# A change to a kernel

A Trainium2 kernel in raw Bass. Each change is traced through the code before it is run; then its result is given, and at the end why.

## The inputs

From the reference program:

~~~python
kernel_name = 'mk_adj_preln_d4_adj_512_2d96b9'
~~~

The reference program's inputs, by name, type and shape:

~~~text
x: float32 [3327, 512]
adj: int32 [3327, 3327]
L0_gnn_W_self: float32 [512, 512]
L0_gnn_b_self: float32 [512]
L0_gnn_W_nb: float32 [512, 512]
L0_gnn_b_nb: float32 [512]
L0_gnn_W_comb: float32 [1024, 512]
L0_gnn_b_comb: float32 [512]
L1_gnn_W: float32 [8, 512, 64]
L1_gnn_a: float32 [8, 128]
L2_gnn_W: float32 [4, 128, 128]
L2_gnn_a: float32 [4, 256]
L3_gnn_W: float32 [512, 512]
L3_gnn_a1: float32 [512]
L3_gnn_a2: float32 [512]
~~~

## The kernel

This version passes the check below. Parts that the changes do not touch are left out, as marked.

~~~python
import concourse.bass as bass
from concourse import mybir
from contextlib import ExitStack
N, D, P = 3327, 512, 128
NT = 26
NEG = -9000000000000000.0
HEADS = [1, 8, 4, 1]
FP32 = mybir.dt.float32
I32 = mybir.dt.int32
ALU = mybir.AluOpType
ACT = mybir.ActivationFunctionType
AX = mybir.AxisListType
class Turns:
    def __init__(self, nc, ctx, name):
        self.sems = {(e, n): ctx.enter_context(nc.semaphore(f"{name}_{e}{n}")) for e in ENGINES for n in (1, 16)}
        self.items = []
        self.last = None
    def turn(self, engine, fn, amount=1):
        item = {"engine": engine, "fn": fn, "amount": amount, "wait": None, "to": None}
        if self.last is not None:
            n = self.last["amount"]
            self.last["to"] = item["wait"] = self.sems[engine, n]
        self.items.append(item)
        self.last = item
    def dma(self, fn):
        self.turn("sync", fn, 16)
    def loop(self, count, body):
        self.turn("sync", None)
        outer, self.items = self.items, []
        start = {"engine": "sync", "fn": None, "amount": 1, "wait": None, "to": None}
        self.items.append(start)
        self.last = start
        body()
        self.turn("sync", None)
        inner, self.items = self.items, outer
        self.items.append({"engine": "loop", "count": count, "items": inner})
        after = {"engine": "sync", "fn": None, "amount": 1, "wait": None, "to": None}
        self.items.append(after)
        self.last = after
    def emit(self, e, name, items=None, i=None):
        for item in self.items if items is None else items:
            if item["engine"] == "loop":
                if any(x["engine"] == name for x in item["items"]):
                    with e.Fori(0, item["count"]) as k:
                        self.emit(e, name, item["items"], k)
                continue
            if item["engine"] != name:
                continue
            if item["wait"] is not None:
                e.wait_ge(item["wait"], 16 if item["wait"] is self.sems[name, 16] else 1)
                e.sem_clear(item["wait"])
            last = item["fn"](e, i) if item["fn"] else None
            if item["to"] is not None:
                if last is None:
                    e.sem_inc(item["to"], 1)
                else:
                    last.then_inc(item["to"], item["amount"])
ENGINES = ["sync", "tensor", "vector", "scalar", "gpsimd"]
def rsqrt_steps(y, var, hv, t):
    guess = float(0x5F3759DF - (1 << 30) - (1 << 22))
    yield lambda e: e.tensor_scalar(hv, var, 1e-5, -0.5, ALU.add, ALU.mult)
    yield lambda e: e.tensor_scalar(y.bitcast(I32), hv.bitcast(I32), -0.5, guess, ALU.mult, ALU.add)
    for _ in range(3):
        yield lambda e: e.tensor_scalar(t, hv, y, y, ALU.mult, ALU.mult)
        yield lambda e: e.tensor_scalar(y, t, 1.5, y, ALU.add, ALU.mult)
def chain_prep(T, nc, g, dr):
    ident, A, B, C, ps = g["ident"], g["wa"], g["wb"], g["wc"], g["ps"]
    WE, row, pr = g["WE"], g["brow"], g["ps2"]
    def rows(x):
        return x.rearrange("(k p) o -> p k o", p=P)
    def transposed(dst, src):
        for k in range(4):
            def tr(e, i, k=k):
                for c in range(4):
                    last = e.transpose(ps[:, c * P:(c + 1) * P], src[:, c, k * P:(k + 1) * P], ident)
# ... lines 76 to 78 left out
    for which, (w, b, half) in enumerate([("W_nb", "b_nb", 1), ("W_self", "b_self", 0)]):
        T.dma(lambda e, i, w=w: e.dma_start(A, rows(dr[w])))
        T.dma(lambda e, i, half=half: e.dma_start(B, rows(dr["W_comb"][half * D:(half + 1) * D, :])))
        T.dma(lambda e, i, b=b: e.dma_start(g["bcol"], dr[b].rearrange("(k p) -> p k", p=P), allow_slow_non_contiguous=True))
        transposed(C, A)
        for k in range(4):
            def mm(e, i, k=k):
                for c in range(4):
                    last = e.matmul(ps, C[:, c, k * P:(k + 1) * P], B[:, c, :], start=c == 0, stop=c == 3)
# ... lines 88 to 90 left out
        T.dma(lambda e, i, which=which: e.dma_start(dr["PW"][which], A.rearrange("p k o -> p (k o)")))
        def mb(e, i, which=which):
            for c in range(4):
                last = e.matmul(pr[0:1, :], g["bcol"][:, c:c + 1], B[:, c, :],
                                start=which == 0 and c == 0, stop=which == 1 and c == 3)
            return last
        T.turn("tensor", mb)
    T.dma(lambda e, i: e.dma_start(row[0:1, 1, :], dr["b_comb"].rearrange("(a n) -> a n", a=1)))
    T.turn("vector", lambda e, i: e.tensor_tensor(row[0:1, 0, :], pr[0:1, :], row[0:1, 1, :], ALU.add))
    T.dma(lambda e, i: e.dma_start(dr["PB"], row[0:1, 0, :]))
    def scores(l):
        F = D // HEADS[l]
        for s in range(2):
            if l < 3:
                src = dr[f"a{l}"][:, s * F:(s + 1) * F].rearrange("(q h) o -> q h o", q=1)
                dst = row[0:1, 0, :].rearrange("q (h o) -> q h o", o=F)
            else:
                src, dst = dr[f"a3{s}"].rearrange("(q o) -> q o", q=1), row[0:1, 0, :]
            T.dma(lambda e, i, src=src, dst=dst: e.dma_start(dst, src))
            T.turn("tensor", lambda e, i: e.matmul(ps, g["ones"][0:1, :], row[0:1, 0, :], start=True, stop=True))
# ... lines 111 to 117 stand in the diff
        T.dma(lambda e, i, h=h: e.dma_start(A[:, :, h * 64:(h + 1) * 64],
                                            dr["W1"][h].rearrange("(k p) o -> p k o", p=P)))
    scores(1)
    T.dma(lambda e, i: e.dma_start(B[:, :, 0:P], dr["W2"].rearrange("h p o -> p h o")))
    parts = [[(0, 1), (1, -1), (2, -1), (3, -1)], [(1, 1), (0, 1), (3, -1), (2, 1)],
             [(2, 1), (3, 1), (0, 1), (1, -1)], [(3, 1), (2, -1), (1, 1), (0, 1)]]
    for q in range(4):
        for b in range(4):
            c, sign = parts[q][b]
            dst = A[:, b, :].rearrange("p (h q o) -> p h q o", h=4, q=4)[:, :, q, :]
            T.turn("vector", lambda e, i, dst=dst, c=c, sign=sign: e.tensor_scalar(
                dst, B[:, :, c * 32:(c + 1) * 32], float(sign), None, ALU.mult))
    scores(2)
    T.dma(lambda e, i: e.dma_start(B, rows(dr["W3"])))
    transposed(A, B)
    scores(3)
def chain_dense(T, nc, g, dr):
    f = g["f"]
    ident, ps, ps2, ps3 = g["ident"], g["ps"], g["ps2"], g["ps3"]
    WE = g["WE"]
    hT = f(0, 4 * N).rearrange("p (k n) -> p k n", n=N)
    WH = f(13312, 26 * D).rearrange("p (t o) -> p t o", o=D)
    base = 13312 * 2
    DB, U = f(base, N), f(base + 3328, N)
    ADJ = f(base + 6656, N).bitcast(I32)
    V = f(base + 9984, N)
    PT = f(base + 13312, NT * P).rearrange("p (t i) -> p t i", i=P)
# ... lines 145 to 148 left out
    XT, YT, VT, H, HT, BI = (f(b2 + D * k, D) for k in range(6))
    W = f(b2 + 3328, 4 * D).rearrange("p (k o) -> p k o", k=4)
    W2 = f(b2 + 3328 + 4 * D, 4 * D).rearrange("p (k o) -> p k o", k=4)
    st = g["small"]
    WDB = f(x0, 4 * P).rearrange("p (k i) -> p k i", i=P)
    def at(e, i):
# ... lines 155 to 171 left out
    for l in range(4):
        NH, F = HEADS[l], D // HEADS[l]
        T.dma(lambda e, i, l=l: e.dma_start(W.rearrange("p k o -> p (k o)"), dr["PW"][0 if l == 0 else l + 1]))
# ... lines 175 to 179 left out
        def nodes(l=l, NH=NH):
# ... lines 181 to 187 left out
            def tr(e, i):
                for k in range(4):
                    last = e.transpose(ps[:, k * P:(k + 1) * P], H[:, k * P:(k + 1) * P], ident)
                return last
            T.turn("tensor", tr)
            T.turn("vector", lambda e, i: e.tensor_copy(HT, ps))
            for k in range(4):
                T.dma(lambda e, i, k=k: e.dma_start(dr["HT"][k, :, at(e, i)], HT[:, k * P:(k + 1) * P]))
            def product(w, n, to):
                def mm(e, i):
                    for k in range(4):
                        last = e.matmul(ps[:, 0:n], HT[:, k * P:(k + 1) * P], w(k), start=k == 0, stop=k == 3)
                    return last
                T.turn("tensor", mm)
            product(lambda k: W[:, k, :], D, None)
            T.turn("vector", lambda e, i: e.tensor_copy(YT, ps))
            T.dma(lambda e, i: e.dma_start(dr["WH"][at(e, i), :], YT))
            if l == 0:
                product(lambda k: W2[:, k, :], D, None)
# ... lines 207 to 213 stand in the diff
        for k in range(4):
            T.dma(lambda e, i, k=k: e.dma_start(hT[:, k, :], dr["HT"][k, :, 0:N]))
        T.dma(lambda e, i: e.dma_start(WH[:, 0:NT - 1, :], dr["WH"][0:(NT - 1) * P, :].rearrange("(t p) o -> p t o", p=P)))
        T.dma(lambda e, i: e.dma_start(WH[0:N - (NT - 1) * P, NT - 1, :], dr["WH"][(NT - 1) * P:N, :]))
# ... lines 218 to 224 stand in the diff
                        for k in range(4):
                            last = e.matmul(ps[:, 0:n], WDB[:, k, :], hT[:, k, j:j + n], start=k == 0, stop=k == 3)
                        return last
                    T.turn("tensor", db)
                    T.turn("vector", lambda e, i, j=j, n=n: e.tensor_copy(DB[:, j:j + n], ps[:, 0:n]))
            def rows(l=l, h=h, F=F):
                T.dma(lambda e, i: e.dma_start(ADJ, dr["adj"][at(e, i), :]))
                if l == 0:
                    T.turn("vector", lambda e, i: e.tensor_scalar(U, ADJ, 0.0, None, ALU.is_gt))
                    T.turn("vector", lambda e, i: e.tensor_reduce(st[:, 10:11], U, AX.X, ALU.add))
                    T.turn("vector", lambda e, i: e.tensor_scalar(st[:, 10:11], st[:, 10:11], 1.0, None, ALU.max))
                else:
                    T.dma(lambda e, i: e.dma_start(st[:, 15:16], dr["S"][at(e, i), h:h + 1], allow_slow_non_contiguous=True))
                    T.turn("vector", lambda e, i: e.tensor_scalar(U, DB, st[:, 15:16], None, ALU.add))
                    T.turn("vector", lambda e, i: e.scalar_tensor_tensor(U, U, 0.2, U, ALU.mult, ALU.max))
                    if l < 3:
                        T.turn("vector", lambda e, i: e.scalar_tensor_tensor(U, ADJ, 0.0, U, ALU.is_gt, ALU.mult))
                        T.turn("vector", lambda e, i: e.tensor_scalar(V, ADJ, 0.0, NEG, ALU.is_le, ALU.mult))
                    else:
                        T.turn("vector", lambda e, i: e.scalar_tensor_tensor(U, ADJ, 0.0, U, ALU.not_equal, ALU.mult))
                        T.turn("vector", lambda e, i: e.tensor_scalar(V, ADJ, 0.0, NEG, ALU.is_equal, ALU.mult))
                    T.turn("vector", lambda e, i: e.tensor_tensor(U, U, V, ALU.add))
                    T.turn("vector", lambda e, i: e.tensor_reduce(st[:, 11:12], U, AX.X, ALU.max))
                    T.turn("vector", lambda e, i: e.tensor_scalar(st[:, 11:12], st[:, 11:12], -1.0, None, ALU.mult))
                    T.turn("scalar", lambda e, i: e.activation(U, U, ACT.Exp, bias=st[:, 11:12], accum_out=st[:, 10:11]))
                T.turn("vector", lambda e, i: e.reciprocal(st[:, 12:13], st[:, 10:11]))
                for c in range(0, NT, 4):
                    js = [(j, min(P, N - j * P)) for j in range(c, min(c + 4, NT))]
                    def tr(e, i, js=js, c=c):
                        for j, n in js:
                            last = e.transpose(ps[0:n, (j - c) * P:(j - c + 1) * P], U[:, j * P:j * P + n], ident)
                        return last
                    T.turn("tensor", tr)
                    full = [j for j, n in js if n == P]
                    T.turn("vector", lambda e, i, c=c, m=len(full): e.tensor_copy(
                        PT[:, c:c + m, :], ps[:, 0:m * P].rearrange("p (t i) -> p t i", i=P)))
                    for j, n in js[len(full):]:
                        T.turn("vector", lambda e, i, j=j, n=n, c=c: e.tensor_copy(
                            PT[0:n, j, :], ps[0:n, (j - c) * P:(j - c + 1) * P]))
                def mm(e, i):
                    for j in range(NT):
                        n = min(P, N - j * P)
                        last = e.matmul(ps2[:, 0:F], PT[0:n, j, :], WH[0:n, j, h * F:(h + 1) * F],
                                        start=j == 0, stop=j == NT - 1)
                    return last
                T.turn("tensor", mm)
                T.turn("vector", lambda e, i: e.tensor_scalar(V[:, 0:F], ps2[:, 0:F], st[:, 12:13], None, ALU.mult))
# ... lines 272 to 277 stand in the diff
def program(nc, ins, out):
    dr = {k: ins[v] for k, v in _W.items()}
    dr.update(x=ins["x"], adj=ins["adj"], out=out)
    with ExitStack() as ctx:
        def scratch(name, shape):
            return nc.dram_tensor(name, shape, FP32, kind="Internal").ap()
        dr["PW"] = scratch("PW", [5, P, 4 * D])
        dr["PB"] = scratch("PB", [1, D])
        dr["XS"] = scratch("XS", [3, N, D])
        dr["Y"] = scratch("Y", [N, D])
        dr["V"] = scratch("V", [N, D])
# ... lines 289 to 297 stand in the diff
        g = {"f": f, "arena_words": words, "ident": misc[:, 0:128], "ones": misc[:, 128:256],
             "WE": misc[:, 256:448].rearrange("p (l k h) -> p l k h", l=3, k=4),
# ... lines 300 to 318 stand in the diff
    import concourse.bacc as _bacc
    from concourse import mybir as _mybir
    from concourse.bass_utils import run_bass_kernel_spmd as _run
    nc = _bacc.Bacc("TRN2", target_bir_lowering=False, num_devices=1)
    arrays, args = {}, {}
    for name in _INS:
        a = _np.ascontiguousarray(inputs[name])
        arrays[f"in_{name}"] = a
        args[name] = nc.dram_tensor(f"in_{name}", a.shape, _mybir.dt.from_np(a.dtype), kind="ExternalInput").ap()
    out = nc.dram_tensor("out_0", (N, D), _mybir.dt.float32, kind="ExternalOutput").ap()
    program(nc, args, out)
    r = _run(nc, [arrays], core_ids=[0])
    return r.results[0]["out_0"]
~~~

## The check

Each version is built for the chip and then run in the instruction-level simulator with its race detector on. The run must end, and the outputs must be finite and agree with the reference within bounds. A version can fail by a data race, a semaphore race, a deadlock, NaN or inf, wrong values, a read of memory that it has not written, or a refusal by the build. The simulator fills memory that was never written with NaN and refuses most reads of bytes that still belong to an earlier tile.

## Change 1, to the kernel above

~~~diff
--- before.py
+++ after.py
@@ -111,7 +111,7 @@
             for k in range(4):
                 T.turn("vector", lambda e, i, k=k: e.tensor_tensor(C[:, k, :], A[:, k, :], ps, ALU.mult))
             T.turn("vector", lambda e, i, s=s: e.tensor_reduce(
-                WE[:, l - 1, :, s * 8:s * 8 + HEADS[l]],
+                WE[:, l - 1, :, 8 - s * 8:8 - s * 8 + HEADS[l]],
                 C.rearrange("p k (h o) -> p k h o", o=F), AX.X, ALU.add))
         T.dma(lambda e, i: e.dma_start(dr["PW"][l + 1], A.rearrange("p k o -> p (k o)")))
     for h in range(8):
@@ -207,7 +207,7 @@
                 T.turn("vector", lambda e, i: e.tensor_tensor(YT, ps, BI, ALU.add))
                 T.dma(lambda e, i: e.dma_start(dr["V"][at(e, i), :], YT))
             else:
-                product(lambda k: WE[:, l - 1, k, 0:NH], NH, None)
+                product(lambda k: WE[:, l - 1, k, 8:8 + NH], NH, None)
                 T.turn("vector", lambda e, i: e.tensor_copy(st[:, 16:16 + NH], ps[:, 0:NH]))
                 T.dma(lambda e, i: e.dma_start(dr["S"][at(e, i), 0:NH], st[:, 16:16 + NH], allow_slow_non_contiguous=True))
         T.loop(NT, nodes)
@@ -218,7 +218,7 @@
         for h in range(NH):
             if l:
                 T.turn("vector", lambda e, i, l=l, h=h: e.tensor_copy(
-                    WDB, WE[:, l - 1, :, 8 + h:9 + h].broadcast_to([P, 4, P])))
+                    WDB, WE[:, l - 1, :, h:h + 1].broadcast_to([P, 4, P])))
                 for j in range(0, N, D):
                     n = min(D, N - j)
                     def db(e, i, j=j, n=n):
@@ -272,6 +272,527 @@
                 T.dma(lambda e, i: e.dma_start(dr["Y"][at(e, i), h * F:(h + 1) * F], V[:, 0:F]))
             T.loop(NT, rows)
     T.loop(NT, lambda: add_layer(4, dr["out"]))
+BF16 = mybir.dt.bfloat16
+FP16 = mybir.dt.float16
+U32 = mybir.dt.uint32
+NC = 5
+NK = 16
+SEG = 416
+NSEG = 8
+ROW = 520
+FAR = 4096.0
+class Queues:
+    def __init__(self, nc, ctx):
+        self.nc, self.ctx = nc, ctx
+        self.sem = {e: ctx.enter_context(nc.semaphore(f"q_{e}")) for e in ENGINES[1:]}
+        self.count = dict.fromkeys(self.sem, 0)
+        self.slots = {}
+        self.marks = {}
+        self.items = {e: [] for e in ENGINES}
+    def op(self, engine, fn, key=None):
+        if key is not None:
+            self.count[engine] += 1
+            assert key not in self.marks, key
+            self.marks[key] = (self.sem[engine], self.count[engine])
+        self.items[engine].append((fn, self.sem[engine] if key is not None else None, 1))
+    def dma(self, engine, fn, slot, key):
+        if slot not in self.slots:
+            self.slots[slot] = [self.ctx.enter_context(self.nc.semaphore(f"d_{slot}")), 0]
+        s = self.slots[slot]
+        s[1] += 16
+        self.marks[key] = (s[0], s[1])
+        self.items[engine].append((fn, s[0], 16))
+    def wait(self, engine, *keys):
+        for key in keys:
+            self.items[engine].append((None, key, 0))
+    def emit(self, e, name):
+        met = {}
+        for fn, x, n in self.items[name]:
+            if fn is None:
+                sem, value = self.marks[x]
+                if met.get(id(sem), 0) < value:
+                    met[id(sem)] = value
+                    e.wait_ge(sem, value)
+            else:
+                last = fn(e)
+                if x is not None:
+                    last.then_inc(x, n)
+def sparse(Q, nc, g, dr):
+    f, psum = g["f"], g["psum"]
+    ident, WE = g["ident"], g["WE"]
+    V, S, T, G, SP = "vector", "scalar", "tensor", "gpsimd", "sync"
+    at = [0]
+    def take(n, shape=None, dt=None):
+        v = f(at[0], n)
+        at[0] += n
+        if dt is not None:
+            v = v.bitcast(dt)
+        return v if shape is None else v.rearrange(shape[0], **shape[1])
+    X = take(NT * D, ("p (t o) -> p t o", dict(o=D)))
+    Sb = take(NT * 320, ("p (t c i) -> p t c i", dict(c=NC, i=P)), BF16)
+    STb = take(NT * 320, ("p (t e) -> p t e", dict(t=NT)), BF16)
+    WL = [take(4 * D, ("p (k o) -> p k o", dict(k=4))) for _ in range(2)]
+    K1 = take(NT * 40, ("p (t c k) -> p t c k", dict(c=NC, k=NK)), BF16)
+    IDX = take(NT * 6, ("p (t c) -> p t c", dict(c=6)), U32)
+    SM = take(2 * NT * 16, ("p (a t h) -> p a t h", dict(a=2, h=16)))
+    R = take(NT * 18, ("p (t c) -> p t c", dict(c=18)))
+    NEGM = take(NT * NK, ("p (t k) -> p t k", dict(k=NK)))
+    DEG, END, FL, RDEG, HS = take(NT), take(NT), take(NT), take(NT), take(4 * NT, ("p (k t) -> p k t", dict(k=4)))
+    UPPER = take(P)
+    I128, K16, EC, ROWID = take(P), take(NK), take(NC), take(1)
+    hsum, mrow = take(4), take(ROW)
+    small = take(64)
+    H = take(D)
+    HT = take(D, ("p (k i) -> p k i", dict(k=4)))
+    WO = [take(ROW) for _ in range(2)]
+    shared = at[0]
+    ADJ = [take(N + 1) for _ in range(2)]
+    HALF = NSEG * SEG // 2
+    IO = take(HALF // 2, None, FP16)
+    MARK = take(HALF, None, FP16)
+    CAND, CAND2 = take(64), take(64)
+    VO = take(D)
+    tmp16 = take(NK)
+    kk, colf, z5 = take(NC), take(NC), take(NC)
+    tmp80 = take(NC * NK, ("p (c k) -> p c k", dict(c=NC)))
+    E640, A640, STF = take(640), take(320, None, FP16), take(640)
+    assert at[0] <= g["arena_words"], at[0]
+    at[0] = shared
+    GB = [take(NC * ROW, ("p (c o) -> p c o", dict(c=NC))) for _ in range(2)]
+    PG = [take(D) for _ in range(3)]
+    S2 = [take(640, ("p (c i) -> p c i", dict(c=NC))) for _ in range(2)]
+    ST32 = take(640)
+    DK = take(NC * NK * 8)
+    EM = take(NK * 8)
+    U5 = take(NC * 8, ("p (c h) -> p c h", dict(c=NC)))
+    P2 = [take(NC * 8, ("p (c h) -> p c h", dict(c=NC))) for _ in range(2)]
+    Y = take(D)
+    VT = [take(D) for _ in range(2)]
+    Y2 = VT[0]
+    rden, u8 = take(8), take(8)
+    end2 = at[0]
+    assert end2 <= g["arena_words"], end2
+    p_ell, p_q, p_t, p_den, p_small = psum[:, 0, :], psum[:, 1, :], psum[:, 4, :], psum[:, 7, :], psum[:, 7, :]
+    p_num = [psum[:, 2, :], psum[:, 3, :]]
+    p_wh = psum[:, 5:7, :].rearrange("p b o -> p (b o)")
+    def rows(t):
+        return min(P, N - t * P)
+    def parts(t):
+        return [(0, P)] if t < NT - 1 else [(0, 112), (112, rows(t))]
+    def vec(fn, *after, key=None, dep=True):
+        if dep and vec.n:
+            Q.wait(V, ("v", vec.n - 1))
+        Q.wait(V, *after)
+        Q.op(V, fn, ("v", vec.n))
+        if key is not None:
+            Q.marks[key] = Q.marks["v", vec.n]
+        vec.n += 1
+    vec.n = 0
+    def pool(fn, key, *after):
+        if pool.last:
+            Q.wait(G, pool.last)
+        Q.wait(G, *after)
+        Q.op(G, fn, key)
+        pool.last = key
+    pool.last = None
+    const = pool
+    const(lambda e: e.iota(IO, pattern=[[1, HALF]], base=1, channel_multiplier=0,
+                           allow_small_or_imprecise_dtypes=True), "iota")
+    const(lambda e: e.memset(MARK, 0.0), "mark0")
+    const(lambda e: e.iota(E640, pattern=[[1, 640]], base=0, channel_multiplier=0,
+                           allow_small_or_imprecise_dtypes=True), "e640")
+    const(lambda e: e.iota(I128, pattern=[[1, P]], base=1, channel_multiplier=0,
+                           allow_small_or_imprecise_dtypes=True), "i128")
+    const(lambda e: e.iota(K16, pattern=[[1, NK]], base=0, channel_multiplier=0,
+                           allow_small_or_imprecise_dtypes=True), "k16")
+    const(lambda e: e.iota(EC, pattern=[[P, NC]], base=0, channel_multiplier=1,
+                           allow_small_or_imprecise_dtypes=True), "ec")
+    const(lambda e: e.iota(ROWID, pattern=[[0, 1]], base=1, channel_multiplier=1,
+                           allow_small_or_imprecise_dtypes=True), "rowid")
+    const(lambda e: e.memset(UPPER, 1.0), "upper0")
+    const(lambda e: e.affine_select(out=UPPER, in_=UPPER, compare_op=ALU.is_gt, fill=0.0, base=0,
+                                    pattern=[[1, P]], channel_multiplier=-1), "upper")
+    const(lambda e: e.memset(mrow, 0.0), "mrow0")
+    const(lambda e: e.memset(SM.rearrange("p a t h -> p (a t h)"), 0.0), "sm0")
+    const(lambda e: e.memset(X[96:P, NT - 1, :], 0.0), "xpad")
+    def load(dst, src, t, slot, key, engine=SP):
+        for n, (a, b) in enumerate(parts(t)):
+            Q.dma(engine, lambda e, a=a, b=b: e.dma_start(dst[a:b, :], src[t * P + a:t * P + b, :]),
+                  f"{slot}_{n}" if n else slot, (key, n))
+        return [(key, n) for n in range(len(parts(t)))]
+    def adj_tile(t):
+        if t >= 2:
+            Q.wait(SP, ("mark", t - 2))
+        if t == NT - 1:
+            Q.wait(SP, "adjpad")
+        return load(ADJ[t % 2].bitcast(I32)[:, 0:N], dr["adj"], t, f"adj{t % 2}", ("adj", t))
+    def weights(l, key):
+        at_, which = {0: (0, 0), 10: (1, 1), 1: (0, 2), 2: (1, 3), 3: (0, 4)}[l]
+        Q.dma(SP, lambda e: e.dma_start(WL[at_].rearrange("p k o -> p (k o)"), dr["PW"][which]), f"wl{at_}", key)
+    adj_keys, x_keys = {}, {}
+    adj_keys[0] = adj_tile(0)
+    weights(0, ("w", 0))
+    weights(10, ("w", 10))
+    Q.wait(SP, "xpad", "mrow0")
+    Q.dma(SP, lambda e: e.dma_start(dr["T"][0][N:N + 1, :], mrow[0:1, 0:D]), "zero", "zero")
+    Q.dma(SP, lambda e: e.dma_start(g["brow"][0:1, 0, :], dr["PB"]), "bias", "bias")
+    for t in range(NT):
+        x_keys[t] = load(X[:, t, :], dr["x"], t, f"x{t % 4}", ("x", t)) if t < 4 else None
+    for t in range(1, 2):
+        adj_keys[t] = adj_tile(t)
+    def layernorm(t, x, after):
+        n = rows(t)
+        st = small[0:n, :]
+        vec(lambda e: e.bn_stats(st[:, 0:6], x[0:n, :]), *after)
+        vec(lambda e: e.bn_aggr(st[:, 6:8], st[:, 0:6]))
+        if ("h", layernorm.n - 1) in Q.marks:
+            Q.wait(V, ("h", layernorm.n - 1))
+        for fn in rsqrt_steps(st[:, 8:9], st[:, 7:8], st[:, 13:14], st[:, 14:15]):
+            vec(fn)
+        vec(lambda e: e.scalar_tensor_tensor(st[:, 9:10], st[:, 6:7], -1.0, st[:, 8:9], ALU.mult, ALU.mult),
+            key=("ln", layernorm.n))
+    layernorm.n = 0
+    def node_h(t, x, m):
+        n = rows(t)
+        Q.wait(S, ("ln", m))
+        if m:
+            Q.wait(S, ("tr", m - 1))
+        Q.op(S, lambda e: e.activation(H[0:n, :], x[0:n, :], ACT.Relu, bias=small[0:n, 9:10], scale=small[0:n, 8:9]),
+             ("h", m))
+    def node_tr(t, m):
+        n = rows(t)
+        Q.wait(T, ("h", m))
+        if m:
+            Q.wait(T, ("ht", m - 1))
+        for k in range(4):
+            Q.op(T, lambda e, k=k: e.transpose(p_t[:, k * P:k * P + n], H[0:n, k * P:(k + 1) * P], ident[0:n, 0:n]),
+                 ("tr", m) if k == 3 else None)
+    def node_ht(t, m, sums):
+        n = rows(t)
+        Q.wait(S, ("tr", m))
+        if m:
+            Q.wait(S, ("proj", m - 1))
+        if sums:
+            for k in range(4):
+                Q.op(S, lambda e, k=k: e.activation(HT[:, k, 0:n], p_t[:, k * P:k * P + n], ACT.Copy,
+                                                    accum_out=HS[:, k, t:t + 1]), ("ht", m) if k == 3 else None)
+        else:
+            Q.op(S, lambda e: e.activation(HT[:, :, 0:n], p_t.rearrange("p (k i) -> p k i", k=4)[:, :, 0:n], ACT.Copy),
+                 ("ht", m))
+    def marks(t):
+        Q.wait(S, *adj_keys[t], "mark0")
+        if t:
+            Q.wait(S, ("scan", t - 1))
+        Q.op(S, lambda e: e.activation(MARK[:, 0:N], ADJ[t % 2].bitcast(I32)[:, 0:N], ACT.Sign), ("mark", t))
+    def scan(t):
+        if t == NT - 3:
+            Q.wait(G, ("mark", t))
+            pool(lambda e: e.memset(ADJ[(NT - 1) % 2][96:P, :], 0.0), "adjpad")
+        vec(lambda e: e.tensor_tensor(MARK.rearrange("p (a n) -> p a n", a=2), MARK.rearrange("p (a n) -> p a n", a=2),
+                                      IO.unsqueeze(1).broadcast_to([P, 2, HALF]), ALU.mult), ("mark", t), "iota")
+        for s in range(NSEG):
+            vec(lambda e, s=s: e.max(CAND[:, s * 8:s * 8 + 8], MARK[:, s * SEG:(s + 1) * SEG]), dep=s == 0,
+                key=("scan", t) if s == NSEG - 1 else None)
+        if t + 1 < NT:
+            marks(t + 1)
+        vec(lambda e: e.tensor_scalar(CAND2[:, 32:64], CAND[:, 32:64], 0.0, float(HALF), ALU.is_gt, ALU.mult))
+        vec(lambda e: e.tensor_tensor(CAND[:, 32:64], CAND[:, 32:64], CAND2[:, 32:64], ALU.add))
+        r = R[:, t, :]
+        vec(lambda e: e.max(r[:, 0:8], CAND))
+        vec(lambda e: e.tensor_reduce(FL[:, t:t + 1], CAND.rearrange("p (s k) -> p s k", k=8)[:, :, 7], AX.X, ALU.max), dep=False)
+        vec(lambda e: e.match_replace(CAND2, r[:, 0:8], CAND, 0.0))
+        vec(lambda e: e.max(r[:, 8:16], CAND2))
+        vec(lambda e: e.tensor_scalar(tmp16, r[:, 0:16], 0.0, 0.0, ALU.is_gt, ALU.add, accum_out=DEG[:, t:t + 1]))
+        vec(lambda e: e.tensor_scalar(tmp16[:, 0:1], DEG[:, t:t + 1], 0.0, float(N + 1), ALU.is_equal, ALU.mult))
+        vec(lambda e: e.tensor_tensor(r[:, 0:1], r[:, 0:1], tmp16[:, 0:1], ALU.add))
+        vec(lambda e: e.tensor_scalar(DEG[:, t:t + 1], DEG[:, t:t + 1], 1.0, None, ALU.max), dep=False, key=("deg", t))
+        vec(lambda e: e.tensor_copy(r[:, 17:18], ROWID), "rowid", dep=False)
+        vec(lambda e: e.tensor_scalar(NEGM[:, t, :], K16, DEG[:, t:t + 1], -1e30, ALU.is_ge, ALU.mult), "k16")
+        Q.wait(T, ("deg", t), "upper")
+        if t:
+            Q.wait(T, ("end", t - 1))
+        Q.op(T, lambda e: e.matmul(p_small[:, 0:1], UPPER, DEG[:, t:t + 1], start=True, stop=True), ("off", t))
+    def lists(t):
+        r = R[:, t, :]
+        vec(lambda e: e.tensor_copy(r[:, 16:17], p_small[:, 0:1]), ("off", t))
+        vec(lambda e: e.tensor_tensor(END[:, t:t + 1], DEG[:, t:t + 1], p_small[:, 0:1], ALU.add), key=("end", t), dep=False)
+        vec(lambda e: e.tensor_scalar(A640, E640, r[:, 16:17], None, ALU.is_ge), "e640")
+        vec(lambda e: e.scalar_tensor_tensor(STF, E640, END[:, t:t + 1], A640, ALU.is_lt, ALU.mult),
+            *([("stb", t - 1), ("edges", t - 1)] if t else []), key=("stf", t))
+        Q.wait(S, ("stf", t))
+        Q.op(S, lambda e: e.activation(STb[:, t, :], STF, ACT.Copy), ("stb", t))
+        Q.wait(T, ("stf", t))
+        if t:
+            Q.wait(T, ("sb", t - 1))
+        for c in range(NC):
+            Q.op(T, lambda e, c=c: e.matmul(p_q[:, c * 18:(c + 1) * 18], STF[:, c * P:(c + 1) * P], r, start=True, stop=True),
+                 ("edges", t) if c == NC - 1 else None)
+        pe = p_q[:, 0:NC * 18].rearrange("p (c k) -> p c k", k=18)
+        vec(lambda e: e.tensor_tensor(kk, EC, pe[:, :, 16], ALU.subtract), ("edges", t), "ec")
+        vec(lambda e: e.tensor_tensor(K1[:, t, :, :], K16.unsqueeze(1).broadcast_to([P, NC, NK]),
+                                      kk.unsqueeze(2).broadcast_to([P, NC, NK]), ALU.is_equal))
+        vec(lambda e: e.tensor_tensor(tmp80, K1[:, t, :, :], pe[:, :, 0:NK], ALU.mult))
+        vec(lambda e: e.tensor_reduce(colf, tmp80, AX.X, ALU.add))
+        vec(lambda e: e.tensor_scalar(z5, colf, 0.0, FAR, ALU.is_equal, ALU.mult))
+        vec(lambda e: e.scalar_tensor_tensor(IDX[:, t, 0:NC], colf, -1.0, z5, ALU.add, ALU.add), key=("idx", t))
+        vec(lambda e: e.tensor_tensor(Sb[:, t, :, :], I128.unsqueeze(1).broadcast_to([P, NC, P]),
+                                      pe[:, :, 17:18].broadcast_to([P, NC, P]), ALU.is_equal), "i128", key=("sb", t))
+    def own(t):
+        n = rows(t)
+        node_tr(t, t)
+        node_ht(t, t, False)
+        def one(which, key):
+            Q.wait(T, ("ht", t), ("w", 10 * which), "bias")
+            if t:
+                Q.wait(T, ("wo", t - 1) if which == 0 else ("vo", t - 1))
+            dst = p_num[which]
+            for k in range(4):
+                Q.op(T, lambda e, k=k: e.matmul(dst[0:n, :], HT[:, k, 0:n], WL[which][:, k, :], start=k == 0,
+                                                stop=k == 3 and which == 0), (key, t) if k == 3 and which == 0 else None)
+            if which:
+                Q.op(T, lambda e: e.matmul(dst[0:n, :], g["ones"][0:1, 0:n], g["brow"][0:1, 0, :], start=False, stop=True), (key, t))
+                Q.marks["proj", t] = Q.marks[key, t]
+            buf = VO if which else WO[0]
+            Q.wait(S, (key, t))
+            if t:
+                Q.wait(S, *[("vout" if which else "tout", 0, t - 1, q) for q in range(len(parts(t - 1)))])
+            Q.op(S, lambda e: e.activation(buf[0:n, 0:D], dst[0:n, :], ACT.Copy), ("vo" if which else "wo", t))
+            Q.wait(SP, ("vo" if which else "wo", t))
+            for q, (a, b) in enumerate(parts(t)):
+                Q.dma(SP, lambda e, a=a, b=b: e.dma_start((dr["V"] if which else dr["T"][0])[t * P + a:t * P + b, :], buf[a:b, 0:D]),
+                      f"{'vout' if which else 'tout'}{q}", ("vout" if which else "tout", 0, t, q))
+        one(0, "pa")
+        one(1, "pb")
+    marks(0)
+    for t in range(NT):
+        scan(t)
+        if t + 2 < NT:
+            adj_keys[t + 2] = adj_tile(t + 2)
+        layernorm.n = t
+        for nt in (t + 1, t + 2, t + 3):
+            if nt < NT and nt >= 4 and x_keys.get(nt) is None:
+                x_keys[nt] = load(X[:, nt, :], dr["x"], nt, f"x{nt % 4}", ("x", nt))
+        layernorm(t, X[:, t, :], x_keys[t])
+        lists(t)
+        node_h(t, X[:, t, :], t)
+        own(t)
+    fl = small[:, 32:36]
+    vec(lambda e: e.tensor_reduce(fl[:, 0:1], FL, AX.X, ALU.max))
+    vec(lambda e: e.tensor_reduce(fl[:, 1:2], R[:, :, 15], AX.X, ALU.max), dep=False)
+    vec(lambda e: e.tensor_reduce(fl[:, 2:3], END, AX.X, ALU.max), dep=False)
+    vec(lambda e: e.tensor_scalar(fl[:, 2:3], fl[:, 2:3], float(NC * P), None, ALU.is_gt))
+    vec(lambda e: e.tensor_reduce(fl[:, 3:4], fl[:, 0:3], AX.X, ALU.max))
+    vec(lambda e: e.reciprocal(RDEG, DEG), key="rdeg")
+    Q.wait(T, "rdeg", ("end", NT - 1))
+    Q.op(T, lambda e: e.matmul(p_small[:, 0:1], g["ones"], fl[:, 3:4], start=True, stop=True), "flag0")
+    vec(lambda e: e.tensor_scalar(g["flag"], p_small[:, 0:1], 0.5, None, ALU.is_gt), "flag0", key="flag")
+    Q.wait(G, "flag", ("stb", NT - 1), ("vo", NT - 1))
+    Q.wait(G, *[("vout", 0, NT - 1, q) for q in range(2)])
+    for s in range(2):
+        pool(lambda e, s=s: e.memset(GB[s].rearrange("p c o -> p (c o)"), 0.0), ("g0", s))
+    for l in range(4):
+        NH, F = HEADS[l], D // HEADS[l]
+        width = ROW if l else D
+        par = l % 2
+        if l < 3:
+            if l == 0:
+                Q.wait(SP, ("proj", NT - 1))
+            else:
+                Q.wait(SP, ("mean", l - 1) if l >= 2 else ("proj", NT - 1))
+            weights(l + 1, ("w", l + 1))
+        tkeys = [("tout", l, t, q) for t in range(NT) for q in range(len(parts(t)))]
+        def gather(t, l=l, width=width, tkeys=tkeys):
+            s = t % 2
+            i = l * NT + t
+            if t == 0:
+                Q.wait(G, *tkeys, ("meanout", l) if l else "zero", ("g0", 0), ("g0", 1))
+            Q.wait(G, ("idx", t))
+            if i >= 2:
+                Q.wait(G, ("pg", i - 2))
+            for c in range(NC):
+                Q.dma(G, lambda e, c=c: e.indirect_dma_start(
+                    GB[s][:, c, 0:width], None, dr["T"][l],
+                    bass.IndirectOffsetOnAxis(ap=IDX[:, t, c:c + 1], axis=0), bounds_check=N, oob_is_err=False),
+                    f"g{s}{c}", ("g", i, c))
+        def alpha(t, l=l, NH=NH, par=par):
+            i, s = l * NT + t, t % 2
+            S32, PE5 = S2[i % 2], P2[i % 2]
+            if i >= 2:
+                Q.wait(S, ("num", i - 2))
+            if i == 0:
+                Q.wait(S, ("g0", 1))
+            Q.op(S, lambda e: e.activation(S32.rearrange("p c i -> p (c i)"), Sb[:, t, :, :].rearrange("p c i -> p (c i)"),
+                                           ACT.Copy), ("s32", i))
+            if l == 0:
+                return
+            if i > NT:
+                Q.wait(S, ("sme", i - 1))
+            Q.op(S, lambda e: e.activation(ST32, STb[:, t, :], ACT.Copy), ("st32", i))
+            d = GB[s][:, :, D:D + NH]
+            dk = DK[:, 0:NC * NK * NH].rearrange("p (c k h) -> p c k h", c=NC, k=NK)
+            vec(lambda e: e.tensor_tensor(dk, K1[:, t, :, :].unsqueeze(3).broadcast_to([P, NC, NK, NH]),
+                                          d.unsqueeze(2).broadcast_to([P, NC, NK, NH]), ALU.mult),
+                *[("g", i, c) for c in range(NC)], key=("dk", i))
+            Q.wait(T, ("dk", i), ("s32", i))
+            for c in range(NC):
+                Q.op(T, lambda e, c=c: e.matmul(p_ell[:, 0:NK * NH], S32[:, c, :], DK[:, c * NK * NH:(c + 1) * NK * NH],
+                                                start=c == 0, stop=c == NC - 1), ("ell", i) if c == NC - 1 else None)
+            em = EM[:, 0:NK * NH].rearrange("p (k h) -> p k h", k=NK)
+            vec(lambda e: e.tensor_tensor(em, p_ell[:, 0:NK * NH].rearrange("p (k h) -> p k h", k=NK),
+                                          NEGM[:, t, :].unsqueeze(2).broadcast_to([P, NK, NH]), ALU.add), ("ell", i))
+            vec(lambda e: e.tensor_reduce(u8[:, 0:NH], EM[:, 0:NK * NH].rearrange("p (k h) -> p h k", k=NK), AX.X, ALU.max))
+            sm = SM[:, par, t, :]
+            vec(lambda e: e.tensor_tensor(u8[:, 0:NH], u8[:, 0:NH], sm[:, 0:NH], ALU.add), ("sm", l, t), "sm0")
+            vec(lambda e: e.scalar_tensor_tensor(sm[:, 8:8 + NH], u8[:, 0:NH], 0.2, u8[:, 0:NH], ALU.mult, ALU.max), key=("m8", i))
+            Q.wait(T, ("m8", i), ("st32", i))
+            for c in range(NC):
+                Q.op(T, lambda e, c=c: e.matmul(p_q[:, c * 16:(c + 1) * 16], ST32[:, c * P:(c + 1) * P], sm, start=True, stop=True),
+                     ("sme", i) if c == NC - 1 else None)
+            pq = p_q[:, 0:NC * 16].rearrange("p (c h) -> p c h", h=16)
+            if i - 1 >= NT:
+                Q.wait(V, ("exp", i - 1))
+            vec(lambda e: e.tensor_tensor(U5[:, :, 0:NH], d, pq[:, :, 0:NH], ALU.add), ("sme", i))
+            vec(lambda e: e.scalar_tensor_tensor(U5[:, :, 0:NH], U5[:, :, 0:NH], 0.2, U5[:, :, 0:NH], ALU.mult, ALU.max))
+            vec(lambda e: e.tensor_tensor(U5[:, :, 0:NH], U5[:, :, 0:NH], pq[:, :, 8:8 + NH], ALU.subtract), key=("u5", i))
+            Q.wait(S, ("u5", i))
+            Q.op(S, lambda e: e.activation(PE5[:, :, 0:NH], U5[:, :, 0:NH], ACT.Exp), ("exp", i))
+        def beta(t, l=l, NH=NH, F=F):
+            i, s = l * NT + t, t % 2
+            num, S32, PE5 = p_num[i % 2], S2[i % 2], P2[i % 2]
+            if l:
+                vec(lambda e: e.tensor_scalar(PE5[:, :, 0:NH], PE5[:, :, 0:NH], 1.0, None, ALU.min), ("exp", i), key=("p", i))
+            if i >= 2:
+                Q.wait(T, ("y", i - 2))
+            for c in range(NC):
+                j = i * NC + c
+                if l:
+                    vec(lambda e, c=c, j=j: e.tensor_tensor(
+                        PG[j % 3].rearrange("p (h o) -> p h o", h=NH), GB[s][:, c, 0:D].rearrange("p (h o) -> p h o", h=NH),
+                        PE5[:, c, 0:NH].unsqueeze(2).broadcast_to([P, NH, F]), ALU.mult),
+                        ("g", i, c), *([("used", j - 3)] if ("used", j - 3) in Q.marks else []), key=("pgc", j), dep=c == 0)
+                    Q.wait(T, ("pgc", j), ("s32", i))
+                    rhs = PG[j % 3]
+                else:
+                    Q.wait(T, ("g", i, c), ("s32", i))
+                    rhs = GB[s][:, c, 0:D]
+                Q.op(T, lambda e, c=c, rhs=rhs: e.matmul(num, S32[:, c, :], rhs, start=c == 0, stop=c == NC - 1), ("used", j))
+            if l:
+                Q.marks["pg", i] = Q.marks["pgc", i * NC + NC - 1]
+                if i > NT:
+                    Q.wait(T, ("rden", i - 1))
+                for c in range(NC):
+                    Q.op(T, lambda e, c=c: e.matmul(p_den[:, 0:NH], S32[:, c, :], PE5[:, c, 0:NH], start=c == 0, stop=c == NC - 1),
+                         ("num", i) if c == NC - 1 else None)
+            else:
+                Q.marks["num", i] = Q.marks["pg", i] = Q.marks["used", i * NC + NC - 1]
+        def gamma(t, l=l, NH=NH, F=F):
+            i = l * NT + t
+            n = rows(t)
+            num = p_num[i % 2]
+            x = X[:, t, :]
+            if l == 0:
+                vec(lambda e: e.scalar_tensor_tensor(Y, num, RDEG[:, t:t + 1], VT[t % 2], ALU.mult, ALU.add),
+                    ("num", i), *[("v", "in", t, q) for q in range(len(parts(t)))], key=("y", i))
+                vec(lambda e: e.scalar_tensor_tensor(x, Y, 0.0, x, ALU.max, ALU.add))
+            else:
+                vec(lambda e: e.reciprocal(rden[:, 0:NH], p_den[:, 0:NH]), ("num", i), key=("rden", i))
+                if l == 3:
+                    if t >= 2:
+                        Q.wait(V, *[("out", t - 2, q) for q in range(len(parts(t - 2)))])
+                    out = VT[t % 2]
+                    vec(lambda e: e.scalar_tensor_tensor(out, num, rden[:, 0:1], x, ALU.mult, ALU.add), key=("y", i))
+                    Q.wait(SP, ("y", i))
+                    for q, (a, b) in enumerate(parts(t)):
+                        Q.dma(SP, lambda e, a=a, b=b: e.dma_start(dr["out"][t * P + a:t * P + b, :], out[a:b, :]),
+                              f"out{t % 2}{q}", ("out", t, q))
+                    return
+                vec(lambda e: e.tensor_tensor(Y.rearrange("p (h o) -> p h o", h=NH), num.rearrange("p (h o) -> p h o", h=NH),
+                                              rden[:, 0:NH].unsqueeze(2).broadcast_to([P, NH, F]), ALU.mult), key=("y", i))
+                if l == 2:
+                    vec(lambda e: e.tensor_scalar(Y2, Y, 0.0, None, ALU.min), key=("mn", i))
+                    Q.wait(S, ("mn", i))
+                    Q.op(S, lambda e: e.activation(Y2, Y2, ACT.Exp), ("elu", i))
+                    vec(lambda e: e.scalar_tensor_tensor(Y, Y, 0.0, x, ALU.max, ALU.add))
+                    vec(lambda e: e.scalar_tensor_tensor(x, Y2, -1.0, Y, ALU.add, ALU.add), ("elu", i))
+                else:
+                    vec(lambda e: e.tensor_tensor(x, x, Y, ALU.add))
+            m = (l + 1) * NT + t
+            layernorm.n = m
+            layernorm(t, x, [])
+            node_h(t, x, m)
+        def delta(t, l=l):
+            if l == 3:
+                return
+            n = rows(t)
+            m = (l + 1) * NT + t
+            w = WL[l % 2]
+            node_tr(t, m)
+            node_ht(t, m, True)
+            Q.wait(T, ("ht", m), ("w", l + 1), ("wo", m - 1))
+            for k in range(4):
+                Q.op(T, lambda e, k=k: e.matmul(p_wh[0:n, 0:D], HT[:, k, 0:n], w[:, k, :], start=k == 0, stop=k == 3))
+            for k in range(4):
+                Q.op(T, lambda e, k=k: e.matmul(p_wh[0:n, D:D + 16], HT[:, k, 0:n], WE[:, l, k, :], start=k == 0, stop=k == 3),
+                     ("proj", m) if k == 3 else None)
+            buf = WO[t % 2]
+            Q.wait(S, ("proj", m))
+            key = lambda q, tt: ("tout", l + 1, tt, q)
+            if t >= 2:
+                Q.wait(S, *[key(q, t - 2) for q in range(len(parts(t - 2)))])
+            elif l:
+                Q.wait(S, *[("tout", l, tt, q) for tt in (NT - 2, NT - 1) for q in range(len(parts(tt)))])
+            else:
+                Q.wait(S, *[("tout", 0, NT - 1, q) for q in range(2)])
+            Q.op(S, lambda e: e.activation(buf[0:n, :], p_wh[0:n, 0:ROW], ACT.Copy), ("wo1", m))
+            Q.op(S, lambda e: e.activation(SM[0:n, (l + 1) % 2, t, 0:8], p_wh[0:n, ROW:ROW + 8], ACT.Copy), ("wo", m))
+            Q.marks["sm", l + 1, t] = Q.marks["wo", m]
+            Q.wait(SP, ("wo1", m))
+            for q, (a, b) in enumerate(parts(t)):
+                Q.dma(SP, lambda e, a=a, b=b: e.dma_start(dr["T"][l + 1][t * P + a:t * P + b, :], buf[a:b, :]),
+                      f"to{t % 2}{q}", key(q, t))
+        def vload(t):
+            if l == 0 and t < NT:
+                if t >= 2:
+                    Q.wait(SP, ("y", t - 2))
+                else:
+                    Q.wait(SP, ("g0", 1), *[("vout", 0, tt, q) for tt in range(NT) for q in range(len(parts(tt)))])
+                for q, (a, b) in enumerate(parts(t)):
+                    Q.dma(SP, lambda e, a=a, b=b: e.dma_start(VT[t % 2][a:b, :], dr["V"][t * P + a:t * P + b, :]),
+                          f"v{t % 2}{q}", ("v", "in", t, q))
+        if l == 0:
+            pool(lambda e: e.memset(VT[(NT - 1) % 2][96:P, :], 0.0), "vpad")
+            Q.wait(SP, "vpad")
+            vload(0)
+            vload(1)
+        gather(0)
+        gather(1)
+        for t in range(NT + 2):
+            if t < NT:
+                alpha(t)
+            if 2 <= t:
+                delta(t - 2)
+            if 1 <= t <= NT:
+                beta(t - 1)
+                gamma(t - 1)
+                vload(t + 1)
+                if t + 1 < NT:
+                    gather(t + 1)
+        if l < 3:
+            m = (l + 1) * NT + NT - 1
+            vec(lambda e: e.tensor_reduce(hsum, HS, AX.X, ALU.add), ("ht", m))
+            vec(lambda e: e.tensor_scalar(hsum, hsum, 1.0 / N, None, ALU.mult), key=("hsum", l))
+            Q.wait(T, ("hsum", l), ("ht", m))
+            for k in range(4):
+                Q.op(T, lambda e, k=k, l=l: e.matmul(p_t[0:1, :], hsum[:, k:k + 1], WL[l % 2][:, k, :], start=k == 0, stop=k == 3),
+                     ("mean", l) if k == 3 else None)
+            Q.wait(S, ("mean", l))
+            if l:
+                Q.wait(S, ("meanout", l))
+            Q.op(S, lambda e: e.activation(mrow[0:1, 0:D], p_t[0:1, :], ACT.Copy), ("mrow", l))
+            Q.wait(T, ("mrow", l))
+            Q.wait(SP, ("mrow", l), "zero")
+            Q.dma(SP, lambda e, l=l: e.dma_start(dr["T"][l + 1][N:N + 1, :], mrow[0:1, :]), "meanout", ("meanout", l + 1))
+    Q.wait(SP, *[("out", t, q) for t in (NT - 2, NT - 1) for q in range(len(parts(t)))])
 _W = {"W_self": "L0_gnn_W_self", "b_self": "L0_gnn_b_self", "W_nb": "L0_gnn_W_nb", "b_nb": "L0_gnn_b_nb",
       "W_comb": "L0_gnn_W_comb", "b_comb": "L0_gnn_b_comb", "W1": "L1_gnn_W", "a1": "L1_gnn_a",
       "W2": "L2_gnn_W", "a2": "L2_gnn_a", "W3": "L3_gnn_W", "a30": "L3_gnn_a1", "a31": "L3_gnn_a2"}
@@ -289,9 +810,11 @@
         dr["WH"] = scratch("WH", [N, D])
         dr["HT"] = scratch("HT", [4, P, N])
         dr["S"] = scratch("S", [N, 8])
-        words = 44000
+        dr["T"] = [scratch(f"T{l}", [N + 1, ROW if l else D]) for l in range(4)]
+        words = 51660
         arena = ctx.enter_context(nc.sbuf_tensor("arena", [P, words], FP32))
-        misc = ctx.enter_context(nc.sbuf_tensor("misc", [P, 1024 + 3 * 64 + 512], FP32))
+        misc = ctx.enter_context(nc.sbuf_tensor("misc", [P, 1536], FP32))
+        flag = ctx.enter_context(nc.sbuf_tensor("flag", [P, 1], I32))
         psum = ctx.enter_context(nc.psum_tensor("psum", [P, 8, D], FP32))
         def f(o, n):
             return arena[:, o:o + n]
@@ -300,19 +823,31 @@
              "bcol": misc[:, 448:452], "small": misc[:, 460:500],
              "brow": misc[:, 512:1536].rearrange("p (a n) -> p a n", a=2),
              "wa": f(0, 2048).rearrange("p (k o) -> p k o", k=4), "wb": f(2048, 2048).rearrange("p (k o) -> p k o", k=4),
-             "wc": f(4096, 2048).rearrange("p (k o) -> p k o", k=4),
+             "wc": f(4096, 2048).rearrange("p (k o) -> p k o", k=4), "flag": flag[:, :], "psum": psum,
              "ps": psum[:, 0, :], "ps2": psum[:, 1, :], "ps3": psum[:, 2, :]}
-        T = Turns(nc, ctx, "turn")
+        def run(name, emit):
+            with nc.Block(name) as block:
+                for engine, on in zip(ENGINES, (block.sync, block.tensor, block.vector, block.scalar, block.gpsimd)):
+                    on(lambda e, engine=engine: emit(e, engine))
+        T = Turns(nc, ctx, "prep")
         T.turn("gpsimd", lambda e, i: e.memset(g["ident"], 0.0))
         T.turn("gpsimd", lambda e, i: e.memset(g["ones"], 1.0))
+        T.turn("gpsimd", lambda e, i: e.memset(misc[:, 256:448], 0.0))
         T.turn("gpsimd", lambda e, i: e.affine_select(out=g["ident"], in_=g["ident"], compare_op=ALU.not_equal,
                                                       fill=1.0, base=0, pattern=[[-1, P]], channel_multiplier=1))
         chain_prep(T, nc, g, dr)
-        chain_dense(T, nc, g, dr)
-        block = ctx.enter_context(nc.Block())
-        for name in ENGINES:
-            {"sync": block.sync, "tensor": block.tensor, "vector": block.vector, "scalar": block.scalar, "gpsimd": block.gpsimd}[name](
-                lambda e, name=name: T.emit(e, name))
+        T.turn("sync", None)
+        run("prep", T.emit)
+        Q = Queues(nc, ctx)
+        sparse(Q, nc, g, dr)
+        run("edges", Q.emit)
+        Dn = Turns(nc, ctx, "dense")
+        chain_dense(Dn, nc, g, dr)
+        def fallback(e, name):
+            full = e.value_load(g["flag"][0:1, 0:1], min_val=0, max_val=1)
+            with e.If(full.eq(1)):
+                Dn.emit(e, name)
+        run("dense", fallback)
 _INS = ["x", "adj", *_W.values()]
 def kernel(**inputs):
     import numpy as _np
~~~

### Trace

**Step 1. Hunks in order.**
- Hunk 1: `WE[:, l - 1, :, 8 - s * 8:...]` moves the s=0 score vector to columns 8.. and s=1 to columns 0...
- Hunk 2: the dense `product` reads `8:8 + NH`.
- Hunk 3: dense `WDB` reads `h:h + 1`.
- Hunk 4: adds `Queues` (monotone semaphores, one per compute engine and one per DMA slot) and `sparse` (arena regions, all eight PSUM banks, tables T0..T3).
- Hunk 5: `words` 51660, `misc` 1536, a `flag` tensor, `dr["T"]`.
- Hunk 6: a WE memset, three blocks, and the dense chain under `e.If`.

**Step 2. WE columns.** Dense s scores come from 8.. and its d scores from 0.., matching the new writer. In `sparse`, `p_wh[0:n, D:D + 16]` takes all 16 columns: 512:520 is d and goes into the table row, while `ROW:ROW + 8` is s and goes into `SM`. Layers with fewer than 8 heads read unfilled columns, which the added memset of `misc[:, 256:448]` covers before `chain_prep`.

**Step 3. Space, in bytes.** The arena is 51660*4 = 206640, misc is 6144, flag is 4, giving 212788. Against about 212,800 that leaves very little. Inside the arena, `shared` starts at 13312+8320+8320+4096+1040+156+832+468+416+104+104+128+128+22+4+520+64+512+512+1040 = 40098. Phase one ends at 51601 and phase two at 51194, so both asserts hold. Any builder constants are not printed; the margin is thin but positive.

**Step 4. Does the neighbour list come out right?** `MARK` is 3328 fp16 and `IO` counts 1..1664, exact in fp16. Segments 4..7 begin at 4*416 = 1664 = HALF, and CAND columns 32:64 gain 1664. Column 3327 stays zero from `mark0`. A full segment, a 16th neighbour or more than 640 edges raises `flag`, and the dense chain then rewrites `out` after the block. Degree zero gets N+1, hence index N: row N is zero in T0 and the mean row afterwards, as uniform softmax needs. An empty edge has col 0, index 4095, above `bounds_check=N`; its `Sb` row is zero, and GB was cleared by `g0`, so its product is finite zero.

**Step 5. Row 127 of tile 25.** `rows(25)` = 127. Who writes row 127? `xpad` zeroes X, and SP waits for it before the loads. `adjpad` zeroes ADJ[1] after mark 23, and adj 25 waits for both. `sm0` covers SM. VT[1] keeps row 127 from tile 23. All are defined values.

**Step 6. Vector self-dependencies.** `vec` waits on its predecessor unless `dep=False`, and every vec increments, so a count covers all earlier ones. In `scan`, DEG max with `dep=False` follows `r[:, 0:1]` add, which waited for the op that read DEG. `FL` reads CAND, whose last add was waited for by the preceding max. The segment maxima write disjoint columns after the multiply. The END add with `dep=False` reads DEG and PSUM, both settled. No hole here.

**Step 7. Phase one hand-offs.** At t=0, `marks(0)` precedes the scan; `marks(1)` waits for scan 0 before overwriting MARK. At t=12, adj 14 waits for mark 12. STF is rewritten only after `("stb", t-1)` and `("edges", t-1)`; bank 7 offset matmuls wait for `("end", t-1)`; bank 1 waits for `("sb", t-1)`; banks 2 and 3 wait for wo and vo of t-1; bank 4 waits for ht of m-1. The x slot for tile 4 is reused at t=1, after own(0) made SP wait for wo 0, which follows x 0. The tout and vout slots never hold two DMAs, because S waits for tile t-1 before refilling the buffer. Since each DMA runs on engines that finish independently, as the Trainium skill's DMA page says, a wait for only the first of two DMAs in flight on one slot could be met by the second's increments; such serial use of a slot avoids that.

**Step 8. Moving into the phase-two overlay.** GB overlies ADJ. The memsets wait for `flag`, stb 25, vo 25 and vout 25. `flag` follows every vector op, hence all marks, and edges before it. S2 at i=0 waits for g0; Y, PG and DK are vector-written later still. VT gets `vpad` after g0, and the loads wait for that plus all vouts.

**Step 9. Rings in the layers.** Take i=26 (layer 1, t=0).
- GB[0]: the gather waits for pg 24, all `tout` keys and meanout 1. For l≥1, pg is the last PG multiply; the U5 read is earlier on vector.
- S2[i%2] waits for `("num", i-2)`, whose matmul is the denominator, after all uses.
- ST32 waits for sme i-1; at i=26 there is no earlier user.
- PG[j%3] waits for used j-3.
- P2: S already waited for num i-2, and u5(i) follows the i-2 vector reads.
- DK: em(i-1) waited for ell i-1, so dk may overwrite.
- SM: layer l reads parity l%2 while delta writes (l+1)%2.

**Step 10. PSUM banks in the layers.** num alternates banks 2 and 3, and T waits for y i-2. Bank 7 waits for rden i-1. Bank 0's next ell follows dk, later than em. Bank 1's next sme follows m8, later than u5 of i-1. Banks 5 and 6 wait for `("wo", m-1)`, S's second read. The mean matmul in bank 4 waits for ht, and T then waits for `mrow`. Accumulation groups sharing a bank are consecutive and complete; the PSUM page's rule on two open groups is not broken.

**Step 11. Can the queues lock?** Iteration t of layer 2: V runs alpha(t), needing g(t), whose gather waits for pg of t-2 in iteration t-1. T runs ell, sme, delta(t-2), beta(t-1). S runs s32, st32, exp(t), delta(t-2), then elu(t-1). V's gamma(t-1) waits for elu, which needs only mn and S's delta; that delta needs T's delta, ahead of beta. No edge points forward. On SP, in layer 0, the delta DMA precedes vload(t+1), which waits for y(t-1). The tail iterations 26 and 27 drop alpha and beta and drain.

**Step 12. Weights, tables, operands.** weights(1) into WL[0] waits for proj 25; weights(2) goes into WL[1], last read in phase one; weights(3) waits for mean 1. PW indices 2, 3, 4 match `dr["PW"][l + 1]`. `dk` has three free dimensions at most; each vector op has one PSUM input; GpSimd touches no PSUM. The key lookups all find a mark by emit time, and lambdas bind function locals.

**Step 13. Weighing.** No fault was followed to a failure. Remaining risk lies in the thin space margin, legality of calls such as `e.max` on fp16 with fp32 output and `value_load` on all engines, large semaphore counts, and omitted lines. The riskiest new access is the gather into GB over buffers still read from two tiles earlier; `Q.wait(G, ("pg", i - 2))` closes it. The forecast is that the version passes.

Verdict before the run: it passes the check (chance of passing: 77 in 100).

### Result

The version passed the check.

## Why change 1 passed

A near version read memory that it had not written, or went out of bounds:

~~~text
RuntimeError: Attempt to read data for sbuf tensor arena (id: 6) accessed memory that's partially uninitialized
~~~

From that version to this one:

~~~diff
--- before.py
+++ after.py
@@ -414,4 +414,5 @@
                                     pattern=[[1, P]], channel_multiplier=-1), "upper")
     const(lambda e: e.memset(mrow, 0.0), "mrow0")
+    const(lambda e: e.memset(SM.rearrange("p a t h -> p (a t h)"), 0.0), "sm0")
     const(lambda e: e.memset(X[96:P, NT - 1, :], 0.0), "xpad")
     def load(dst, src, t, slot, key, engine=SP):
@@ -642,5 +643,5 @@
             vec(lambda e: e.tensor_reduce(u8[:, 0:NH], EM[:, 0:NK * NH].rearrange("p (k h) -> p h k", k=NK), AX.X, ALU.max))
             sm = SM[:, par, t, :]
-            vec(lambda e: e.tensor_tensor(u8[:, 0:NH], u8[:, 0:NH], sm[:, 0:NH], ALU.add), ("sm", l, t))
+            vec(lambda e: e.tensor_tensor(u8[:, 0:NH], u8[:, 0:NH], sm[:, 0:NH], ALU.add), ("sm", l, t), "sm0")
             vec(lambda e: e.scalar_tensor_tensor(sm[:, 8:8 + NH], u8[:, 0:NH], 0.2, u8[:, 0:NH], ALU.mult, ALU.max), key=("m8", i))
             Q.wait(T, ("m8", i), ("st32", i))
~~~

The forecast held. The easiest break was the padding that matmul and vector operands take in full. `sm = SM[:, par, t, :]` is all 128 partitions and 16 columns, yet the only score writer is `SM[0:n, (l + 1) % 2, t, 0:8]` with `n = rows(t)`, and `scalar_tensor_tensor` fills only `8:8 + NH`.

Two gaps result. At t=25, n is 3327 - 25*128 = 127, so partition 127 has no scores when the `u8` add reads `sm[:, 0:NH]`. At l=2, NH is 4 and parity 0 has had no earlier user, so columns 12:16 are unwritten when the `ST32` matmul reads `sm`.

The line that closes both is `e.memset(SM.rearrange("p a t h -> p (a t h)"), 0.0)`, ordered by the `"sm0"` wait on the `u8` add; the matmul follows through `("m8", i)`.

The near version lacks exactly that memset and wait, and its message says `arena` was read "partially uninitialized". No pair is named; in program order the likely first read is the `u8` add at l=1, t=25, partition 127. The rule is the checker's: every byte of a matmul or vector input must have been written, even where the result is unused. What a chip would have computed from stale bytes was not run.

The trace in hindsight. Step 5 decided it: it asked who writes row 127 and answered "`sm0` covers SM". It missed the second gap, columns 12:16 of SM at l=2, which the same memset covers.

Step 11 is false: "The tail iterations 26 and 27 drop alpha and beta". The guard `1 <= t <= NT` with NT = 26 still runs beta(25) and gamma(25) at t=26; only t=27 drops both.

Step 9 slips at its own index: at i=26 the mark `("num", 24)` belongs to layer 0, where it is the last `used` matmul; `num` is the denominator matmul only for l≥1. The wait still covers every use of S2.

Step 3 recounts: 40098, 51601 and 51194.

The result settles, for build and simulator, the doubts of step 13: space, `e.max` on fp16, `value_load` and semaphore counts. Step 13 also counts the omitted lines as a risk; the pass covers them for the build, and in the simulator only where they ran.

To carry over. When a short last tile or a smaller head count fills part of a buffer that a later operand reads whole, list the unwritten partitions and columns for each layer and parity, and find the memset and the wait that precede the first full read.
